# A change to a kernel

A Trainium2 kernel in raw Bass. Each change is traced through the code before it is run; then its result is given, and at the end why.

## The inputs

From the reference program:

~~~python
kernel_name = 'mk_flamingo_gated_d1_seqx_r8_158b79'
~~~

The reference program's inputs, by name, type and shape:

~~~text
x: float32 [4, 256, 256]
ctx_512: float32 [4, 256, 64]
g_xattn: float32 [1]
g_ffn: float32 [1]
L0_xattn_W_k: float32 [64, 64]
L0_xattn_b_k: float32 [64]
L0_xattn_ln_gamma: float32 [256]
L0_xattn_ln_beta: float32 [256]
L0_ffn_gate_weight: float32 [16, 256]
L0_ffn_e_score_correction_bias: float32 [16]
L0_ffn_gate_w: float32 [16, 128, 256]
L0_ffn_up_w: float32 [16, 128, 256]
L0_ffn_down_w: float32 [16, 256, 128]
L0_ffn_sh_gate_w: float32 [256, 256]
L0_ffn_sh_up_w: float32 [256, 256]
L0_ffn_sh_down_w: float32 [256, 256]
~~~

## The kernel

This version passes the check below. Parts that the changes do not touch are left out, as marked.

~~~python
from contextlib import ExitStack
import concourse.bass as bass
from concourse import mybir
F32 = mybir.dt.float32
F32R = mybir.dt.float32r
ALU = mybir.AluOpType
ACT = mybir.ActivationFunctionType
AX = mybir.AxisListType
P = 128
B, S, D = 4, 256, 256
CD = 64
E, FE = 16, 128
FS = 256
GROUPS, TOPK_GROUPS, TOPK = 4, 2, 4
ROUTED_SCALE = 2.5
NT = B * S // P
HALF = 4
HTOK = HALF * P
C = D // P
NSH = FS // P
NF = NSH + E
WCOL = 2 * C * P + D
GU = 2 * C * P
SIM_SCALE = float(D) ** -0.5
LN_EPS, SIM_EPS = 1e-5, 1e-6
# ... lines 26 to 31 stand in the diff
VROW = 2 * S + E + 2
def build(nc, x, xt, wk_aug, ctx_t, ctx_rows, vecs, route_w, w_packed, out):
    x_v = x.rearrange("(t p) d -> p t d", p=P)
    out_v = out.rearrange("(t p) d -> p t d", p=P)
    w_v = w_packed.rearrange("n p c -> p n c")
    weight_rows = nc.dram_tensor("weight_rows", (2 * E, HTOK), F32, kind="Internal").ap()
    with ExitStack() as ctx:
        def sb(name, shape, dt=F32):
            return ctx.enter_context(nc.sbuf_tensor(name, shape, dt))
        def sem(name):
            return ctx.enter_context(nc.semaphore(name))
        bank = [ctx.enter_context(nc.psum_tensor(f"bank{i}", [P, 512], F32)) for i in range(8)]
        gate_ps, up_ps = bank[0:2], bank[2:4]
        acc_ps = [bank[4:6], bank[6:8]]
        square_ps, offset_ps = bank[5], bank[4]
        u_ps = [bank[3], bank[5], bank[5], bank[4]]
        r_ps = [bank[2], bank[3], bank[2], bank[3]]
        sim_ps, scaled_ps = [bank[0], bank[1], bank[6], bank[7]], [bank[6], bank[7]]
        hT_ps = [bank[2], bank[5], bank[6], bank[7]]
        logitT_ps, logit_ps = [bank[4], bank[6]], [bank[5], bank[7]]
        first_row_ps = bank[6]
        ident = sb("ident", [P, P])
        before = sb("before", [P, GROUPS, GROUPS])
        zeros = sb("zeros", [P, HTOK], F32R)
        half_neg = sb("half_neg", [P, 2])
        vec = sb("vec", [P, VROW])
        gamma, beta = vec[:, V_GAMMA:V_GAMMA + S], vec[:, V_BETA:V_BETA + S]
        gates = sb("gates", [P, 2])
        wk = sb("wk", [CD, CA])
# ... lines 61 to 66 stand in the diff
        gw_parts = sb("gw_parts", [P, C, 2 * E], F32R)
        uT = sb("uT", [CA, B, S])
        uT_gamma = sb("uT_gamma", [CA, 2, S])
# ... lines 70 to 76 stand in the diff
        hid = sb("hid", [P, NT, D])
        hT_hi = sb("hT_hi", [P, 2, C, HTOK], F32R)
        hT_lo = sb("hT_lo", [P, 2, C, HTOK], F32R)
        stats = sb("stats", [P, 3, NT, 6])
        meanvar = sb("meanvar", [P, 3, NT, 2])
        var_eps = sb("var_eps", [P, 3, NT])
        rstd = sb("rstd", [P, 3, NT])
        row_eps = sb("row_eps", [P, NT])
        neg_max = sb("neg_max", [P, NT])
        exp_sum = sb("exp_sum", [P, NT])
# ... lines 87 to 107 left out
        w_raw = sb("w_raw", [P, NF, WCOL])
        w_hi, w_lo = sb("w_hi", [P, 2, GU], F32R), sb("w_lo", [P, 2, GU], F32R)
        d_hi, d_lo = sb("d_hi", [P, 3, D], F32R), sb("d_lo", [P, 3, D], F32R)
        w_row = sb("w_row", [P, 2, HTOK])
        weighted = sb("weighted", [P, 2, HTOK])
        act_hi, act_lo = sb("act_hi", [P, 3, HTOK], F32R), sb("act_lo", [P, 3, HTOK], F32R)
        x_in = [sem(f"x_in{b}") for b in range(B)]
        xT_in = [sem(f"xT_in{b}") for b in range(B)]
# ... lines 116 to 121 stand in the diff
        out_done = sem("out_done")
        ident_ready, consts_ready = sem("ident_ready"), sem("consts_ready")
# ... lines 124 to 130 stand in the diff
        var_ready, rstd_ready = sem("var_ready"), sem("rstd_ready")
        def per_batch(name):
# ... lines 133 to 139 stand in the diff
        hThi_ready, hTlo_ready = per_batch("hThi_ready"), per_batch("hTlo_ready")
        gwhi_ready, gwlo_ready = sem("gwhi_ready"), sem("gwlo_ready")
        logitT_done, logitT_ready = sem("logitT_done"), sem("logitT_ready")
        logit_done, route_logit_ready, score_ready = sem("logit_done"), sem("route_logit_ready"), sem("score_ready")
        weights_ready, blk_ready, first_row_done = sem("weights_ready"), sem("blk_ready"), sem("first_row_done")
        hi_gu, hi_d = sem("hi_gu"), sem("hi_d")
        lo_gu, lo_d = sem("lo_gu"), sem("lo_d")
        gate_done, up_done, down_done = sem("gate_done"), sem("up_done"), sem("down_done")
        silu_done, weighted_done = sem("silu_done"), sem("weighted_done")
        act_done, acthi_done, actlo_done = sem("act_done"), sem("acthi_done"), sem("actlo_done")
        res_ready = sem("res_ready")
        block = ctx.enter_context(nc.Block())
        def tiles(b):
            return (2 * b, 2 * b + 1)
# ... lines 154 to 161 left out
        def each_step(eng, step, between):
            for k in range(2 * NF):
                step(k, k % 2)
                for piece in between.get(k, ()):
                    piece()
        def store(eng, first, last):
            eng.dma_start(out_v[:, first:last, :], x1[:, first:last, :]).then_inc(out_done, 16)
# ... lines 169 to 177 stand in the diff
                rows = weight_rows[h * E:(h + 1) * E, :].rearrange("(c n) (t q k) -> c q (n t) k", c=2, q=4, k=32)
                for c in range(2):
# ... lines 180 to 191 stand in the diff
            load_x(1)
            load_slice(0, 0)
            load_slice(1, 1)
# ... lines 195 to 198 left out
            ahead = 8
            for n in range(2, ahead):
                sp.wait_ge(w_in[n % 2], 16 * (n // 2))
# ... lines 202 to 226 stand in the diff
            for t in (4, 6):
                sp.wait_ge(res_ready, t + 1)
                store(sp, t, t + 1)
            sp.wait_ge(out_done, 16 * 6)
        @block.gpsimd
        def _(pool):
            nc.gpsimd.memset(half_neg[:], -0.5).then_inc(consts_ready, 1)
# ... lines 234 to 237 left out
            nc.gpsimd.memset(before[:], 0.0).then_inc(consts_ready, 1)
# ... lines 239 to 244 left out
            def root(layer, b):
                roots[0] += 1
                pool.wait_ge(var_ready, roots[0])
                t = slice(2 * b, 2 * b + 2)
                nc.gpsimd.tensor_tensor(rstd[:, layer, t], var_eps[:, layer, t], half_neg[:], ALU.pow)\
                  .then_inc(rstd_ready, 1)
            def low_gu(k):
                pool.wait_ge(hi_gu, k + 1)
                nc.gpsimd.tensor_tensor(w_lo[:, k % 2, :], w_raw[:, k % NF, 0:GU], w_hi[:, k % 2, :].bitcast(F32),
                                        ALU.subtract).then_inc(lo_gu, 1)
            def low_d(k):
                pool.wait_ge(hi_d, k + 1)
                nc.gpsimd.tensor_tensor(d_lo[:, k % 3, :], w_raw[:, k % NF, GU:WCOL], d_hi[:, k % 3, :].bitcast(F32),
                                        ALU.subtract).then_inc(lo_d, 1)
            def step(k, par):
                if k + 2 < 2 * NF:
                    low_gu(k + 2)
# ... lines 262 to 295 stand in the diff
                if k >= 2:
                    act.wait_ge(up_done, k - 1)
                nc.scalar.copy(w_hi[:, k % 2, :], w_raw[:, k % NF, 0:GU]).then_inc(hi_gu, 1)
            def high_d(k):
                if k >= 3:
                    act.wait_ge(down_done, k - 2)
                nc.scalar.copy(d_hi[:, k % 3, :], w_raw[:, k % NF, GU:WCOL]).then_inc(hi_d, 1)
# ... lines 303 to 308 left out
            def offset_copy(b):
                act.wait_ge(offset_done, b + 1)
                nc.scalar.activation(square[:, b, CD:CA], offset_ps[0:CA, 0:1], ACT.Copy,
                                     scale=-1.0 / S if b < 2 else 1.0 / S).then_inc(offset_ready, 1)
            def u_copy(b):
                act.wait_ge(u_done, b + 1)
                nc.scalar.copy(uT[:, b, :], u_ps[b][0:CA, 0:S]).then_inc(u_ready, 1)
# ... lines 316 to 326 stand in the diff
                               hT_ps[b][:, :].rearrange("p (c t) -> p c t", c=C)).then_inc(hThi_ready[b], 1)
            def logitT_copy(h):
                act.wait_ge(logitT_done, h + 1)
                nc.scalar.copy(logitT[:, h, :], logitT_ps[h][0:2 * E, :]).then_inc(logitT_ready, 1)
            def logit_exp(h):
                act.wait_ge(route_logit_ready, h + 1)
                nc.scalar.activation(inv_score[:, h, :, :], route_logit[:, h, :, :], ACT.Exp, scale=-1.0)\
                  .then_inc(score_ready, 1)
            def step(k, par):
                act.wait_ge(gate_done, k + 1)
                routed = not shared_or_late(k)
                if not routed and k >= 2:
                    act.wait_ge(act_done, k - 1)
                nc.scalar.activation(gate_ps[par][:, :] if routed else weighted[:, par, :], gate_ps[par][:, :], ACT.Silu)\
                  .then_inc(silu_done, 1)
                if k in table_change:
                    table_change[k]()
# ... lines 344 to 380 stand in the diff
                store(act, t, t + 1)
        @block.vector
        def _(dve):
            order = [0]
            def mark(ins):
                order[0] += 1
                ins.then_inc(dve_order, 1)
                return order[0]
            def link(ins):
                dve.wait_ge(dve_order, mark(ins))
# ... lines 391 to 397 left out
            def copy_square():
                dve.wait_ge(square_done, 1)
                nc.vector.tensor_copy(square[:], square_ps[0:CA, 0:CA].unsqueeze(1).to_broadcast([CA, B + 1, CA]))\
                  .then_inc(square_ready, 1)
# ... lines 402 to 406 left out
            def normalise(layer, b, n_root, source, dst, ready):
                dve.wait_ge(rstd_ready, n_root)
                for t in tiles(b):
                    nc.vector.tensor_scalar(dst[:, t, :], source[:, t, :], meanvar[:, layer, t, 0:1],
                                            rstd[:, layer, t:t + 1], ALU.subtract, ALU.mult).then_inc(ready[b], 1)
            def x_stats(b):
                dve.wait_ge(x_in[b], 16)
                ts = mean_var(0, b, lambda t: xs[:, t, :])
                link(nc.vector.tensor_scalar(row_eps[:, ts], meanvar[:, 0, ts, 1], ROW_EPS, ROW_EPS * LN_EPS,
                                             ALU.mult, ALU.add))
            def columns(ps, t):
                return ps[:, (t % 2) * S:(t % 2 + 1) * S]
            def sim_stats(b):
                dve.wait_ge(sim_done[b], 1)
                ts = mean_var(1, b, lambda t: columns(sim_ps[b], t))
                nc.vector.tensor_tensor(var_eps[:, 1, ts], meanvar[:, 1, ts, 1], row_eps[:, ts], ALU.add)\
# ... lines 423 to 446 stand in the diff
            def attention_scale(b):
                ts = slice(2 * b, 2 * b + 2)
                dve.wait_ge(exp_ready[b], 2)
                link(nc.vector.reciprocal(exp_rec[:, ts], exp_sum[:, ts]))
                nc.vector.tensor_scalar(attn_scale[:, ts], exp_rec[:, ts], gates[:, 0:1], None, ALU.mult)\
                  .then_inc(scale_ready[b], 1)
            def residual(b):
                dve.wait_ge(scale_ready[b], 1)
                for t in tiles(b):
                    nc.vector.scalar_tensor_tensor(x1[:, t, :], prob[:, t, :], attn_scale[:, t:t + 1], xs[:, t, :],
                                                   ALU.mult, ALU.add).then_inc(x1_ready[b], 1)
            def x1_stats(b):
                dve.wait_ge(x1_ready[b], 2)
                ts = mean_var(2, b, lambda t: x1[:, t, :])
                nc.vector.tensor_scalar(var_eps[:, 2, ts], meanvar[:, 2, ts, 1], LN_EPS, None, ALU.add)\
                  .then_inc(var_ready, 1)
            def hidden_low(b):
                dve.wait_ge(hThi_ready[b], 1)
                cols = slice(b % 2 * S, (b % 2 + 1) * S)
# ... lines 466 to 474 stand in the diff
                    nc.vector.tensor_tensor(weighted[:, par, :], gate_ps[par][:, :], w_row[:, par, :], ALU.mult)\
# ... lines 476 to 504 stand in the diff
                dve.wait_ge(logit_done, h + 1)
                both = logit_ps[h][:, 0:HALF * 2 * E].rearrange("p (t r e) -> p t e r", r=2, e=E)
                nc.vector.tensor_reduce(route_logit[:, h, :, :], both, AX.X, ALU.add).then_inc(route_logit_ready, 1)
            def score_groups(h):
                dve.wait_ge(score_ready, h + 1)
                bias = vec[:, V_BIAS:V_BIAS + E].unsqueeze(1).to_broadcast([P, HALF, E])
                link(nc.vector.tensor_scalar(inv_score[:, h], inv_score[:, h], 1.0, None, ALU.add))
                link(nc.vector.reciprocal(score[:, HALF * h:HALF * h + HALF, :], inv_score[:, h]))
                link(nc.vector.tensor_tensor(choice[:], score[:, HALF * h:HALF * h + HALF, :], bias, ALU.add))
                nc.vector.tensor_tensor(pairs[:, :, 0:3], member[:, :, 0:3], member[:, :, 1:4], ALU.add)
                nc.vector.tensor_tensor(pairs[:, :, 3:5], member[:, :, 0:2], member[:, :, 2:4], ALU.add)
                link(nc.vector.tensor_tensor(pairs[:, :, 5:6], member[:, :, 0:1], member[:, :, 3:4], ALU.add))
                link(nc.vector.tensor_reduce(gscore[:].rearrange("p t g -> p (t g)"), pairs[:], AX.X, ALU.max))
# ... lines 518 to 540 left out
            def pick_experts(h):
# ... lines 542 to 547 left out
                ins = nc.vector.tensor_tensor(w_tok[:, h, :, :].rearrange("p e t -> p t e"), pick_w[:],
                                              w_rec[:].unsqueeze(2).to_broadcast([P, HALF, E]), ALU.mult)
                ins.then_inc(weights_ready, 1)
# ... lines 551 to 553 left out
            def result(b):
                dve.wait_ge(down_done, summed(b))
# ... lines 556 to 609 stand in the diff
            result(2)
            result(3)
        @block.tensor
        def _(pe):
            def squared():
                pe.wait_ge(wk_in, 16)
                nc.tensor.matmul(square_ps[0:CA, 0:CA], wk[:], wk[:], start=True, stop=True).then_inc(square_done, 1)
            def offset(b):
                if b < 2:
                    pe.wait_ge(sum_dve, b + 1)
                else:
# ... lines 621 to 632 stand in the diff
                    pe.wait_ge(mid_act, b - 1)
                if b == 2:
                    pe.wait_ge(u_ready, 2)
                nc.tensor.matmul(u_ps[b][0:CA, 0:S], square[:, b, :], cT_mid[:, b, :], start=True, stop=True)\
                  .then_inc(u_done, 1)
            def gathered(b):
                pe.wait_ge(xT_in[b], 16)
                pe.wait_ge((rows0_in, rows1_in, rows_in, rows_in)[b], 16)
                if b == 1:
                    pe.wait_ge(u_ready, 1)
                if b >= 2:
                    pe.wait_ge(r_ready, b - 1)
                for c in range(C):
                    last = nc.tensor.matmul(r_ps[b][0:CA, 0:S], rows[:, b, c, :], xT[:, b, c, :],
                                            start=(c == 0), stop=(c == C - 1), skip_group_check=True)
                last.then_inc(r_done, 1)
            def transposes(b, dst, source, ready, done):
                for i, t in enumerate(tiles(b)):
                    pe.wait_ge(ready[b], i + 1)
                    for c in range(C):
                        last = nc.tensor.transpose(dst[b][:, c * S + i * P:c * S + (i + 1) * P],
                                                   source[:, t, c * P:(c + 1) * P], ident[:])
                last.then_inc(done[b], 1)
# ... lines 656 to 661 stand in the diff
                last.then_inc(sim_done[b], 1)
            def similarity_gamma(b):
                pe.wait_ge(u_gamma_ready, b + 1)
# ... lines 665 to 673 stand in the diff
                    pe.wait_ge(hThi_ready[b], 1)
                pe.wait_ge(gwlo_ready, 1)
                pe.wait_ge(u_ready, B)
# ... lines 677 to 680 left out
                for i, (c, m) in enumerate(moving):
# ... lines 682 to 684 left out
                    last = nc.tensor.matmul(logitT_ps[h][0:2 * E, :], gw_parts[:, c, :], m[:, h, c, :],
                                            start=(i == 0), stop=(i == len(moving) - 1))
                last.then_inc(logitT_done, 1)
            def route_back(h):
                pe.wait_ge(logitT_ready, h + 1)
                for t in range(HALF):
                    last = nc.tensor.transpose(logit_ps[h][:, t * 2 * E:(t + 1) * 2 * E],
                                               logitT[:, h, t * P:(t + 1) * P], ident[0:2 * E, 0:2 * E])
                last.then_inc(logit_done, 1)
# ... lines 694 to 725 left out
            def early_up(k, b):
                pe.wait_ge(hTlo_ready[0], 1)
                if k == 1:
                    pe.wait_ge(r_ready, 4)
                return early(k, up_ps[k], C * P, b)
            def gate_up(k, par, half):
                pe.wait_ge(hi_gu, k + 1)
                moving = [(hT_hi[:, half, c, :], hT_lo[:, half, c, :]) for c in range(C)]
                if k >= 2:
                    pe.wait_ge(act_done, k - 1)
                if k < 2:
                    early_gate(k, 1).then_inc(gate_done, 1)
                    if k == 0:
                        route(0)
                    else:
# ... lines 741 to 750 stand in the diff
                pe.wait_ge(hi_d, k + 1)
                pe.wait_ge(lo_d, k + 1)
                for s, toks in enumerate(spans(k)):
                    span = range(toks.start // P, toks.stop // P)
                    pe.wait_ge(acthi_done, k + (s + 1))
                    for t in span:
                        acc = acc_ps[half][t // 2][:, t % 2 * D:(t % 2 + 1) * D]
                        own = slice(t * P, (t + 1) * P)
# ... lines 759 to 762 left out
                    pe.wait_ge(actlo_done, k + (s + 1))
                    for t in span:
                        acc = acc_ps[half][t // 2][:, t % 2 * D:(t % 2 + 1) * D]
                        own = slice(t * P, (t + 1) * P)
                        last = nc.tensor.matmul(acc, act_lo[:, par, own], d_hi[:, par, :], start=False, stop=True,
                                                skip_group_check=True)
                    last.then_inc(down_done, 1)
            def step(k, par):
                gate_up(k, par, k // NF)
                if k >= 2:
# ... lines 773 to 821 stand in the diff
def kernel(x, ctx_512, g_xattn, g_ffn, L0_xattn_W_k, L0_xattn_b_k, L0_xattn_ln_gamma, L0_xattn_ln_beta,
           L0_ffn_gate_weight, L0_ffn_e_score_correction_bias, L0_ffn_gate_w, L0_ffn_up_w, L0_ffn_down_w,
# ... lines 824 to 838 left out
    ctx_rows = np.concatenate([arr(ctx_512), np.ones((B, S, 1), np.float32)], axis=2)
# ... lines 840 to 859 left out
~~~

## The check

Each version is built for the chip and then run in the instruction-level simulator with its race detector on. The run must end, and the outputs must be finite and agree with the reference within bounds. A version can fail by a data race, a semaphore race, a deadlock, NaN or inf, wrong values, a read of memory that it has not written, or a refusal by the build. The simulator fills memory that was never written with NaN and refuses most reads of bytes that still belong to an earlier tile.

## Change 1, to the kernel above

~~~diff
--- before.py
+++ after.py
@@ -26,6 +26,7 @@
 CA = CD + 1
 ROW_EPS = SIM_EPS / SIM_SCALE ** 2 * S ** 2
 PEN = float(2.0 ** 127)
+BIG = 3.0e38
 OUT_OF_GROUP = -PEN / 2
 WEIGHTED_LAST = (NSH, NSH + 1)
 V_GAMMA, V_BETA, V_BIAS, V_GATES = 0, S, 2 * S, 2 * S + E
@@ -61,6 +62,9 @@
         cT = sb("cT", [CA, B, S])
         cT_mid = sb("cT_mid", [CA, B, S])
         ctx_sum = sb("ctx_sum", [CA, B])
+        gamma_key = sb("gamma_key", [CA, S])
+        beta_neg = sb("beta_neg", [P, S])
+        table = sb("table", [P, 2])
         rows = sb("rows", [P, B, C, CA])
         square = sb("square", [CA, B + 1, CA])
         gw = sb("gw", [P, C, E])
@@ -70,7 +74,7 @@
         rT = sb("rT", [CA, B, S])
         xs = sb("xs", [P, NT, D])
         xT = sb("xT", [P, B, C, S])
-        scaled = sb("scaled", [P, HALF, S])
+        scaled = sb("scaled", [P, NT, S])
         logit = sb("logit", [P, NT, S])
         prob = sb("prob", [P, NT, S])
         x1 = sb("x1", [P, NT, D])
@@ -116,6 +120,7 @@
         wk_in, vec_in, gw_in = sem("wk_in"), sem("vec_in"), sem("gw_in")
         cT0_in, cT1_in, cT_in = sem("cT0_in"), sem("cT1_in"), sem("cT_in")
         rows0_in, rows1_in, rows_in = sem("rows0_in"), sem("rows1_in"), sem("rows_in")
+        gamma_in, gamma_neg = sem("gamma_in"), sem("gamma_neg")
         w_in = [sem(f"w_in{i}") for i in range(2)]
         row_in = [sem(f"row_in{i}") for i in range(2)]
         rows_out = [sem(f"rows_out{c}") for c in range(2)]
@@ -124,7 +129,7 @@
         gates_ready, zeros_ready, warm_done = sem("gates_ready"), sem("zeros_ready"), sem("warm_done")
         square_done, square_ready = sem("square_done"), sem("square_ready")
         sum_dve, sum_act, mid_dve, mid_act = sem("sum_dve"), sem("sum_act"), sem("mid_dve"), sem("mid_act")
-        offset_done, offset_ready = sem("offset_done"), sem("offset_ready")
+        offset_done, offset_ready, offset0_ready = sem("offset_done"), sem("offset_ready"), sem("offset0_ready")
         u_done, u_ready, u_gamma_ready = sem("u_done"), sem("u_ready"), sem("u_gamma_ready")
         r_done, r_ready = sem("r_done"), sem("r_ready")
         dve_order = sem("dve_order")
@@ -133,7 +138,7 @@
             return [sem(f"{name}{b}") for b in range(B)]
         sim_done, sim_read = per_batch("sim_done"), per_batch("sim_read")
         logit_ready = per_batch("logit_ready")
-        scaled_done = sem("scaled_done")
+        scaled_done, scaled_read = sem("scaled_done"), sem("scaled_read")
         scale_ready, x1_ready = per_batch("scale_ready"), per_batch("x1_ready")
         max_ready, exp_ready = per_batch("max_ready"), per_batch("exp_ready")
         hid_ready, hT_done = per_batch("hid_ready"), per_batch("hT_done")
@@ -169,9 +174,9 @@
         @block.sync
         def _(sp):
             def load_slice(n, par):
-                sp.dma_start(w_raw[:, bass.ds(n, 1), :], w_v[:, bass.ds(n, 1), :]).then_inc(w_in[par], 16)
+                sp.dma_start(w_raw[:, n, :], w_v[:, n, :]).then_inc(w_in[par], 16)
             def load_row(row, par):
-                sp.dma_start(w_row[:, par, :], weight_rows[bass.ds(row, 1), :].partition_broadcast(P)
+                sp.dma_start(w_row[:, par, :], weight_rows[row:row + 1, :].partition_broadcast(P)
                              .rearrange("p o t -> p (o t)")).then_inc(row_in[par], 16)
             def write_rows(h):
                 sp.wait_ge(blk_ready, h + 1)
@@ -180,12 +185,9 @@
                     sp.dma_start(rows[c], w_blk[:, h, 32 * c:32 * c + 32]).then_inc(rows_out[c], 16)
             def load_x(b):
                 sp.dma_start(xs[:, 2 * b:2 * b + 2, :], x_v[:, 2 * b:2 * b + 2, :]).then_inc(x_in[b], 16)
-            def load_rows(first, last, landed):
-                sp.dma_start(rows[:, first:last, :, :].rearrange("p b c e -> p b (c e)"), ctx_rows[:, first:last, :])\
-                  .then_inc(landed, 16)
             def load_xT(b):
                 sp.dma_start(xT[:, b, :, :].rearrange("p c t -> p (c t)"), xt[b]).then_inc(xT_in[b], 16)
-            load_rows(0, 1, rows0_in)
+            sp.dma_start(cT[:, 0, :], ctx_t[:, 0, :]).then_inc(cT0_in, 16)
             load_xT(0)
             load_x(0)
             load_xT(1)
@@ -202,25 +204,23 @@
                 load_slice(n, n % 2)
             write_rows(0)
             sp.wait_ge(rows_out[0], 16)
-            load_row(1, 1)
-            sp.wait_ge(rows_out[1], 16)
-            with sp.Fori(ahead // 2, NF // 2) as j:
-                for s in range(2):
-                    sp.wait_ge(w_in[s], 16 * j)
-                    load_slice(2 * j + s, s)
-                    sp.wait_ge(act_done, 2 * j + (s + 1 - ahead + NSH))
-                    load_row(2 * j + (s + 2 - ahead), s)
-            with sp.Fori(NF // 2, NF // 2 + (E - 2 - (NF - ahead)) // 2) as j:
-                for s in range(2):
-                    sp.wait_ge(act_done, 2 * j + (s + 1 - ahead + NSH))
-                    load_row(2 * j + (s + 2 - ahead), s)
+            for r in (1, 2):
+                load_row(r, r % 2)
+            for r in range(3, E):
+                n = r + ahead - 3
+                if n < NF:
+                    sp.wait_ge(w_in[n % 2], 16 * (n // 2))
+                    load_slice(n, n % 2)
+                if r == E // 2:
+                    sp.wait_ge(rows_out[1], 16)
+                sp.wait_ge(actlo_done, r - 1 + NSH)
+                load_row(r, r % 2)
             write_rows(1)
             for c in range(2):
                 sp.wait_ge(rows_out[c], 32)
-            with sp.Fori(E // 2, E) as j:
-                for s in range(2):
-                    sp.wait_ge(act_done, 2 * j + (s - 1 + 2 * NSH))
-                    load_row(2 * j + s, s)
+            for r in range(E, 2 * E):
+                sp.wait_ge(actlo_done, r - 1 + (NSH if r < E + 2 else 2 * NSH))
+                load_row(r, r % 2)
             for b in range(2):
                 sp.wait_ge(res_ready, 2 * b + 2)
                 store(sp, 2 * b, 2 * b + 2)
@@ -262,34 +262,39 @@
                 low_d(k)
             def u_times_gamma(b):
                 pool.wait_ge(u_ready, b + 1)
-                nc.gpsimd.tensor_tensor(uT_gamma[:, b, :], uT[:, b, :], gamma[0:CA, :], ALU.mult)\
+                nc.gpsimd.tensor_tensor(uT_gamma[:, b, :], uT[:, b, :], gamma_key[:], ALU.mult)\
                   .then_inc(u_gamma_ready, 1)
-            pool.wait_ge(vec_in, 16)
+            pool.wait_ge(gamma_neg, 1)
             u_times_gamma(0)
+            root(1, 0)
             u_times_gamma(1)
-            root(1, 0)
             root(1, 1)
+            low_gu(0)
+            root(2, 0)
             pool.wait_ge(gwhi_ready, 1)
             nc.gpsimd.tensor_tensor(gw_parts[:, :, E:2 * E], gw[:], gw_parts[:, :, 0:E].bitcast(F32), ALU.subtract)\
               .then_inc(gwlo_ready, 1)
-            low_gu(0)
             low_gu(1)
-            root(2, 0)
             root(2, 1)
-            pool.wait_ge(hid_ready[1], 2)
-            root(1, 2)
-            each_step(pool, step, {2: [lambda: root(1, 3)], 8: [lambda: root(2, 2)], 10: [lambda: root(2, 3)]})
+            each_step(pool, step, {2: [lambda: root(1, 2)], 3: [lambda: root(1, 3)], 9: [lambda: root(2, 2)], 11: [lambda: root(2, 3)]})
         @block.scalar
         def _(act):
             def load_context(first, last, landed):
                 act.dma_start(cT[:, first:last, :], ctx_t[:, first:last, :]).then_inc(landed, 16)
+            def load_rows(first, last, landed):
+                act.dma_start(rows[:, first:last, :, :].rearrange("p b c e -> p b (c e)"), ctx_rows[:, first:last, :])\
+                   .then_inc(landed, 16)
             act.dma_start(wk[:], wk_aug).then_inc(wk_in, 16)
-            load_context(0, 1, cT0_in)
+            load_rows(0, 1, rows0_in)
+            act.dma_start(gamma_key[:], vecs[:, V_GAMMA:V_GAMMA + S].partition_broadcast(CA).rearrange("p o v -> p (o v)"))\
+               .then_inc(gamma_in, 16)
+            act.wait_ge(consts_ready, 1)
+            nc.scalar.activation(table[:], half_neg[:], ACT.Exp)
             load_context(1, 2, cT1_in)
-            act.dma_start(rows[:, 1, :, :].rearrange("p c e -> p (c e)"), ctx_rows[:, 1, :]).then_inc(rows1_in, 16)
+            load_rows(1, 2, rows1_in)
             act.dma_start(vec[:], vecs.partition_broadcast(P).rearrange("p o v -> p (o v)")).then_inc(vec_in, 16)
             load_context(2, B, cT_in)
-            act.dma_start(rows[:, 2:B, :, :].rearrange("p b c e -> p b (c e)"), ctx_rows[:, 2:B, :]).then_inc(rows_in, 16)
+            load_rows(2, B, rows_in)
             act.dma_start(gw[:], route_w.rearrange("(c p) e -> p c e", p=P)).then_inc(gw_in, 16)
             def high_gu(k):
                 act.wait_ge(w_in[k % 2], 16 * (k % NF // 2) + 16)
@@ -316,11 +321,17 @@
             def r_copy(b):
                 act.wait_ge(r_done, b + 1)
                 nc.scalar.copy(rT[:, b, :], r_ps[b][0:CA, 0:S]).then_inc(r_ready, 1)
+            def scale_rows(b):
+                act.wait_ge(rstd_ready, b + 1)
+                for i, t in enumerate(tiles(b)):
+                    act.wait_ge(scaled_done, 2 * b + i + 1)
+                    nc.scalar.activation(scaled[:, t, :], scaled_ps[b][:, i * S:(i + 1) * S], ACT.Identity,
+                                         scale=rstd[:, 1, t:t + 1]).then_inc(scaled_read, 1)
             def softmax_exp(b):
-                act.wait_ge(max_ready[b], 1)
-                for t in tiles(b):
+                for i, t in enumerate(tiles(b)):
+                    act.wait_ge(max_ready[b], i + 1 if b < 2 else 1)
                     nc.scalar.activation(prob[:, t, :], logit[:, t, :], ACT.Exp, bias=neg_max[:, t:t + 1],
-                                         accum_out=exp_sum[:, t:t + 1]).then_inc(exp_ready[b], 1)
+                                         scale=-1.0 if b < 2 else 1.0, accum_out=exp_sum[:, t:t + 1]).then_inc(exp_ready[b], 1)
             def hidden_high(b):
                 act.wait_ge(hT_done[b], 1)
                 nc.scalar.copy(hT_hi[:, b // 2, :, b % 2 * S:(b % 2 + 1) * S],
@@ -344,37 +355,38 @@
                 if k + 2 < 2 * NF:
                     high_gu(k + 2)
                 high_d(k)
-            table_change = {6: lambda: (softmax_exp(2), softmax_exp(3)), 15: lambda: logit_exp(1)}
-            offset_copy(0)
+            table_change = {7: lambda: (softmax_exp(2), softmax_exp(3)), 16: lambda: logit_exp(1)}
+            u_copy(0)
             r_copy(0)
-            u_copy(0)
             offset_copy(1)
+            r_copy(1)
             u_copy(1)
-            r_copy(1)
+            scale_rows(0)
+            softmax_exp(0)
+            high_gu(0)
             act.wait_ge(vec_in, 16)
             nc.scalar.activation(gates[:], vec[:, V_GATES:V_GATES + 2], ACT.Tanh).then_inc(gates_ready, 1)
+            scale_rows(1)
+            act.wait_ge(gw_in, 16)
+            nc.scalar.copy(gw_parts[:, :, 0:E], gw[:]).then_inc(gwhi_ready, 1)
+            r_copy(2)
+            r_copy(3)
+            high_gu(1)
+            softmax_exp(1)
+            hidden_high(0)
             act.wait_ge(cT_in, 16)
             centre_context(2)
+            offset_copy(2)
             centre_context(3)
-            act.wait_ge(gw_in, 16)
-            nc.scalar.copy(gw_parts[:, :, 0:E], gw[:]).then_inc(gwhi_ready, 1)
-            softmax_exp(0)
-            offset_copy(2)
-            high_gu(0)
-            r_copy(2)
-            r_copy(3)
             u_copy(2)
+            hidden_high(1)
             offset_copy(3)
             u_copy(3)
-            high_gu(1)
-            hidden_high(0)
-            softmax_exp(1)
-            hidden_high(1)
             logitT_copy(0)
             logit_exp(0)
             each_step(act, step, {
-                12: [lambda: hidden_high(2), lambda: hidden_high(3)],
-                13: [lambda: logitT_copy(1)],
+                13: [lambda: hidden_high(2), lambda: hidden_high(3)],
+                14: [lambda: logitT_copy(1)],
             })
             for t in (5, 7):
                 act.wait_ge(res_ready, t + 1)
@@ -423,24 +435,24 @@
                   .then_inc(var_ready, 1)
             def sim_scale(b):
                 for t in tiles(b):
-                    nc.vector.tensor_tensor(scaled[:, t - HALF, :], columns(sim_ps[b], t), gamma, ALU.mult)\
+                    nc.vector.tensor_tensor(scaled[:, t, :], columns(sim_ps[b], t), gamma, ALU.mult)\
                       .then_inc(sim_read[b], 1)
             def row_logits(b, n_root):
-                if b < 2:
-                    dve.wait_ge(scaled_done, b + 1)
-                else:
-                    dve.wait_ge(sim_read[b], 2)
+                dve.wait_ge(sim_read[b], 2)
                 dve.wait_ge(rstd_ready, n_root)
                 for t in tiles(b):
-                    of = columns(scaled_ps[b], t) if b < 2 else scaled[:, t - HALF, :]
-                    ins = nc.vector.scalar_tensor_tensor(logit[:, t, :], of, rstd[:, 1, t:t + 1], beta,
-                                                         ALU.mult, ALU.add)
-                    ins.then_inc(sim_read[b] if b < 2 else logit_ready[b], 1)
+                    nc.vector.scalar_tensor_tensor(logit[:, t, :], scaled[:, t, :], rstd[:, 1, t:t + 1], beta,
+                                                   ALU.mult, ALU.add).then_inc(logit_ready[b], 1)
             def row_max(b):
-                dve.wait_ge(sim_read[b] if b < 2 else logit_ready[b], 2)
+                dve.wait_ge(logit_ready[b], 2)
                 ts = slice(2 * b, 2 * b + 2)
                 nc.vector.tensor_reduce(neg_max[:, ts], logit[:, ts, :], AX.X, ALU.max, negate=True)\
                   .then_inc(max_ready[b], 1)
+            def sim_logits_negative(b):
+                for i, t in enumerate(tiles(b)):
+                    dve.wait_ge(scaled_read, 2 * b + i + 1)
+                    nc.vector.tensor_tensor_reduce(logit[:, t, :], scaled[:, t, :], beta_neg[:], 1.0, BIG, ALU.add, ALU.min,
+                                                   neg_max[:, t:t + 1]).then_inc(max_ready[b], 1)
             def sim_logits(b, n_root):
                 row_logits(b, n_root)
                 row_max(b)
@@ -466,9 +478,27 @@
                 nc.vector.tensor_tensor(hT_lo[:, b // 2, :, cols], hT_ps[b][:, :].rearrange("p (c t) -> p c t", c=C),
                                         hT_hi[:, b // 2, :, cols].bitcast(F32), ALU.subtract)\
                   .then_inc(hTlo_ready[b], 1)
+            def weighted_late(k, par):
+                ins = nc.vector.tensor_tensor(weighted[:, par, :], up_ps[par][:, :], weighted[:, par, :], ALU.mult)
+                ins.then_inc(act_done, 1)
+                dve.wait_ge(act_done, k + 1)
+            def late_parts(k):
+                par, own = k % 2, k % 3
+                if k == NSH:
+                    dve.wait_ge(first_row_done, 1)
+                    row = first_row_ps[:, :]
+                else:
+                    dve.wait_ge(row_in[par], 16)
+                    row = w_row[:, par, :]
+                if k >= 3:
+                    dve.wait_ge(down_done, k - 2)
+                nc.vector.tensor_tensor(act_hi[:, own, :], row, weighted[:, par, :], ALU.mult).then_inc(acthi_done, 1)
+                link(nc.vector.tensor_tensor(weighted[:, par, :], row, weighted[:, par, :], ALU.mult))
+                dve.wait_ge(acthi_done, k + 1)
+                nc.vector.tensor_tensor(act_lo[:, own, :], weighted[:, par, :], act_hi[:, own, :].bitcast(F32),
+                                        ALU.subtract).then_inc(actlo_done, 1)
             def step(k, par):
                 dve.wait_ge(silu_done, k + 1)
-                late = k in WEIGHTED_LAST
                 if not shared_or_late(k):
                     routed = k + (1 - NSH if k < NF else 1 - 2 * NSH)
                     dve.wait_ge(row_in[par], 8 * (routed - (1 - par)))
@@ -476,29 +506,23 @@
                       .then_inc(weighted_done, 1)
                     dve.wait_ge(weighted_done, routed - len(WEIGHTED_LAST))
                 dve.wait_ge(up_done, k + 1)
+                if k in WEIGHTED_LAST:
+                    weighted_late(k, par)
+                    return
                 own = k % 3
                 if k >= 3:
                     dve.wait_ge(down_done, k - 2)
-                if late:
-                    link(nc.vector.tensor_tensor(weighted[:, par, :], up_ps[par][:, :], weighted[:, par, :], ALU.mult))
-                    if k == NSH:
-                        dve.wait_ge(first_row_done, 1)
-                        row = first_row_ps[:, :]
-                    else:
-                        dve.wait_ge(row_in[par], 16)
-                        row = w_row[:, par, :]
-                else:
-                    row = up_ps[par][:, :]
+                up = up_ps[par]
                 for toks in spans(k):
-                    nc.vector.tensor_tensor(act_hi[:, own, toks], row[:, toks], weighted[:, par, toks], ALU.mult)\
+                    nc.vector.tensor_tensor(act_hi[:, own, toks], up[:, toks], weighted[:, par, toks], ALU.mult)\
                       .then_inc(acthi_done, 1)
                 for toks in spans(k):
-                    nc.vector.tensor_tensor(up_ps[par][:, toks], row[:, toks], weighted[:, par, toks], ALU.mult)\
+                    nc.vector.tensor_tensor(up[:, toks], up[:, toks], weighted[:, par, toks], ALU.mult)\
                       .then_inc(act_done, 1)
                 for s, toks in enumerate(spans(k)):
                     dve.wait_ge(acthi_done, k + (s + 1))
                     dve.wait_ge(act_done, k + (s + 1))
-                    nc.vector.tensor_tensor(act_lo[:, own, toks], up_ps[par][:, toks],
+                    nc.vector.tensor_tensor(act_lo[:, own, toks], up[:, toks],
                                             act_hi[:, own, toks].bitcast(F32), ALU.subtract).then_inc(actlo_done, 1)
             member = choice[:].rearrange("p t (g m) -> p (t g) m", g=GROUPS)
             def add_logits(h):
@@ -556,54 +580,56 @@
                 for i, t in enumerate(tiles(b)):
                     nc.vector.scalar_tensor_tensor(x1[:, t, :], acc_ps[b // 2][b % 2][:, i * D:(i + 1) * D], gates[:, 1:2],
                                                    x1[:, t, :], ALU.mult, ALU.add).then_inc(res_ready, 1)
-            nc.vector.memset(zeros[:].bitcast(F32), 0.0).then_inc(zeros_ready, 1)
-            copy_square()
+            nc.vector.memset(zeros[:, 0:P].bitcast(F32), 0.0).then_inc(zeros_ready, 1)
+            nc.vector.memset(zeros[:, P:HTOK].bitcast(F32), 0.0).then_inc(zeros_ready, 1)
             dve.wait_ge(cT0_in, 16)
             centre_context(0)
+            copy_square()
+            dve.wait_ge(gamma_in, 16)
+            nc.vector.tensor_scalar(gamma_key[:], gamma_key[:], -1.0, None, ALU.mult).then_inc(gamma_neg, 1)
+            dve.wait_ge(offset_done, 1)
+            nc.vector.tensor_scalar(square[:, 0, CD:CA], offset_ps[0:CA, 0:1], -1.0 / S, None, ALU.mult)\
+              .then_inc(offset0_ready, 1)
             dve.wait_ge(cT1_in, 16)
             centre_context(1)
             x_stats(0)
-            sim_stats(0)
             x_stats(1)
             dve.wait_ge(vec_in, 16)
-            sim_logits(0, 1)
+            link(nc.vector.tensor_scalar(beta_neg[:], beta, -1.0, None, ALU.mult))
+            sim_stats(0)
+            sim_logits_negative(0)
             sim_stats(1)
             dve.wait_ge(gates_ready, 1)
             attention_scale(0)
             residual(0)
             x1_stats(0)
-            row_logits(1, 2)
+            sim_logits_negative(1)
             normalise(2, 0, 3, x1, hid, hid_ready)
-            row_max(1)
-            hidden_low(0)
             attention_scale(1)
             residual(1)
+            hidden_low(0)
             x1_stats(1)
             x_stats(2)
             normalise(2, 1, 4, x1, hid, hid_ready)
-            sim_stats(2)
-            sim_scale(2)
             hidden_low(1)
-            x_stats(3)
             dve.wait_ge(consts_ready, 2 + 2 * GROUPS - 1)
-            add_logits(0)
-            score_groups(0)
             each_step(dve, step, {
-                0: [rank_groups, mask_groups],
-                1: [lambda: pick_experts(0)],
-                2: [lambda: sim_stats(3), lambda: sim_scale(3)],
-                4: [lambda: sim_logits(2, 5)],
-                5: [lambda: sim_logits(3, 6)],
-                7: [lambda: attention_scale(2), lambda: residual(2)],
-                8: [lambda: x1_stats(2)],
-                9: [lambda: attention_scale(3), lambda: residual(3)],
-                10: [lambda: x1_stats(3)],
-                11: [lambda: normalise(2, 2, 7, x1, hid, hid_ready), lambda: normalise(2, 3, 8, x1, hid, hid_ready)],
-                12: [lambda: hidden_low(2), lambda: hidden_low(3)],
-                14: [lambda: add_logits(1)],
-                15: [lambda: score_groups(1), rank_groups],
-                16: [mask_groups],
-                17: [lambda: pick_experts(1)],
+                0: [],
+                1: [lambda: add_logits(0), lambda: score_groups(0), rank_groups, mask_groups, lambda: pick_experts(0)],
+                2: [lambda: sim_stats(2), lambda: sim_scale(2)],
+                3: [lambda: late_parts(2), lambda: x_stats(3), lambda: sim_stats(3), lambda: late_parts(3)],
+                4: [lambda: sim_scale(3)],
+                5: [lambda: sim_logits(2, 5)],
+                6: [lambda: sim_logits(3, 6)],
+                8: [lambda: attention_scale(2), lambda: residual(2)],
+                9: [lambda: x1_stats(2)],
+                10: [lambda: attention_scale(3), lambda: residual(3)],
+                11: [lambda: x1_stats(3)],
+                12: [lambda: normalise(2, 2, 7, x1, hid, hid_ready), lambda: normalise(2, 3, 8, x1, hid, hid_ready)],
+                13: [lambda: hidden_low(2), lambda: hidden_low(3)],
+                15: [lambda: add_logits(1)],
+                16: [lambda: score_groups(1), rank_groups],
+                17: [mask_groups, lambda: pick_experts(1)],
                 NF + 1: [lambda: result(0)],
                 NF + 2: [lambda: result(1)],
             })
@@ -621,12 +647,17 @@
                     pe.wait_ge(sum_act, b - 1)
                 if b == 0:
                     pe.wait_ge(square_ready, 1)
+                elif b == 1:
+                    pe.wait_ge(offset0_ready, 1)
                 else:
-                    pe.wait_ge(offset_ready, b)
+                    pe.wait_ge(offset_ready, b - 1)
                 nc.tensor.matmul(offset_ps[0:CA, 0:1], square[0:CD, B, :], ctx_sum[0:CD, b:b + 1], start=True, stop=True)\
                   .then_inc(offset_done, 1)
             def projected(b):
-                pe.wait_ge(offset_ready, b + 1)
+                if b == 0:
+                    pe.wait_ge(offset0_ready, 1)
+                else:
+                    pe.wait_ge(offset_ready, b)
                 if b < 2:
                     pe.wait_ge(mid_dve, b + 1)
                 else:
@@ -656,6 +687,8 @@
             def similarity(b):
                 pe.wait_ge(r_ready, b + 1)
                 pe.wait_ge(u_ready, b + 1)
+                if b >= 2:
+                    pe.wait_ge(scaled_read, 2 * (b - 1))
                 for i in range(2):
                     last = nc.tensor.matmul(sim_ps[b][:, i * S:(i + 1) * S], rT[:, b, i * P:(i + 1) * P], uT[:, b, :],
                                             start=True, stop=True)
@@ -665,9 +698,10 @@
                 for i in range(2):
                     last = nc.tensor.matmul(scaled_ps[b][:, i * S:(i + 1) * S], rT[:, b, i * P:(i + 1) * P],
                                             uT_gamma[:, b, :], start=True, stop=True)
-                last.then_inc(scaled_done, 1)
+                    last.then_inc(scaled_done, 1)
             def hidden(b):
-                pe.wait_ge(sim_read[b], 2)
+                if b >= 2:
+                    pe.wait_ge(sim_read[b], 2)
                 transposes(b, hT_ps, hid, hid_ready, hT_done)
             def route(h):
                 for b in (2 * h, 2 * h + 1):
@@ -741,10 +775,10 @@
                         route_back(0)
                     early_up(k, 1).then_inc(up_done, 1)
                     return
-                midway = first_row if k == NSH + 1 else None
+                midway = first_row if k == NSH + 2 else None
                 product(k, gate_ps[par][:, :], 0, moving, par, midway).then_inc(gate_done, 1)
                 if k >= 2:
-                    pe.wait_ge(actlo_done, k - 1)
+                    pe.wait_ge(act_done if k - 2 in WEIGHTED_LAST else actlo_done, k - 1)
                 product(k, up_ps[par][:, :], C * P, moving, par).then_inc(up_done, 1)
             def down(k):
                 par, half, start = k % 3, k // NF, k % NF == 0
@@ -773,49 +807,53 @@
                     if k % NF == 2:
                         pe.wait_ge(score_ready, k // NF + 1)
                     down(k - 2)
-            def keep_warm(n, spare):
+            def keep_warm(n, spare, cols=HTOK):
                 for i in range(n):
-                    last = nc.tensor.matmul(spare[:, :], zeros[:, 0:P], zeros[:], start=True, stop=True)
+                    last = nc.tensor.matmul(spare[:, 0:cols], zeros[:, 0:P], zeros[:, 0:cols], start=True, stop=True)
                 last.then_inc(warm_done, 1)
             pe.wait_ge(zeros_ready, 1)
-            keep_warm(5, bank[7])
+            keep_warm(3, bank[7], P)
+            pe.wait_ge(zeros_ready, 2)
+            keep_warm(4, bank[7])
             squared()
-            keep_warm(5, bank[7])
+            keep_warm(2, bank[7])
             offset(0)
+            keep_warm(2, bank[7])
+            projected(0)
+            keep_warm(1, bank[7])
             gathered(0)
-            projected(0)
-            keep_warm(2, bank[7])
             offset(1)
-            projected(1)
             similarity(0)
             gathered(1)
-            keep_warm(3, bank[7])
+            projected(1)
             similarity_gamma(0)
+            keep_warm(1, bank[7])
             similarity(1)
-            offset(2)
             similarity_gamma(1)
-            keep_warm(2, bank[2])
+            pe.wait_ge(var_ready, 1)
+            keep_warm(2, bank[0])
             gathered(2)
             gathered(3)
-            projected(2)
-            offset(3)
-            projected(3)
-            pe.wait_ge(sim_read[0], 2)
-            keep_warm(4, bank[0])
+            keep_warm(9, bank[0])
             pe.wait_ge(ident_ready, 2)
             pe.wait_ge(r_ready, 3)
             hidden(0)
-            similarity(2)
+            keep_warm(2, bank[0])
             early_gate(0, 0)
             early_up(0, 0)
+            offset(2)
             early_gate(1, 0)
+            projected(2)
+            early_up(1, 0)
             hidden(1)
-            similarity(3)
-            early_up(1, 0)
+            offset(3)
+            similarity(2)
+            projected(3)
             each_step(pe, step, {
-                12: [lambda: hidden(2), lambda: hidden(3)],
-                13: [lambda: route(1)],
-                14: [lambda: route_back(1)],
+                0: [lambda: similarity(3)],
+                13: [lambda: hidden(2), lambda: hidden(3)],
+                14: [lambda: route(1)],
+                15: [lambda: route_back(1)],
             })
             down(2 * NF - 2)
             down(2 * NF - 1)
~~~

### Trace

1. Hunks in order.
 - Constant BIG = 3.0e38 added.
 - SBUF: gamma_key [65,256], beta_neg [128,256], table [128,2]; scaled grows from 4 to 8 tiles.
 - Semaphores gamma_in, gamma_neg, offset0_ready, scaled_read.
 - SP: Python-unrolled row and slice loads, gated on actlo_done; cT batch 0 moves to SP, rows batch 0 to ACT.
 - Pool: u_times_gamma reads gamma_key; the places of the roots among the other work change.
 - ACT: a dummy Exp into table, scale_rows, softmax_exp with scale -1 for b<2, new order.
 - DVE: sim_logits_negative, weighted_late and late_parts for k=2,3, offset 0 scaling, zeros memset in two parts.
 - PE: offset and projected waits, similarity wait on scaled_read, first_row in step 4's slot (k == NSH+2), keep_warm sizes.

2. Space. New bytes per partition: gamma_key 1024, beta_neg 1024, table 8, scaled +4096, about 6.0 KiB. Printed large tensors: w_raw 18 x 768 x 4 = 55296; hT_hi and hT_lo 8192 each; w_hi, w_lo 4096 each; d_hi, d_lo 3072 each; act_hi, act_lo 6144 each; w_row and weighted 4096 each; xs, xT, logit, prob, x1, hid, scaled 8192 each, 57344 in all. These reach about 164 KiB. With cT, cT_mid, uT, rT at 4096 each, about 16 KiB, and rows 4 x 2 x 65 x 4 = 2080, uT_gamma 2048, zeros 2048, vec about 2.1 KiB, square 1300, before and ident under 1 KiB, the printed sum stays near 190 KiB. Lines 87 to 107 are left out, so the total cannot be closed; the Trainium skill gives about 208 KiB usable.

3. SP rows. Does a row load overwrite w_row while DVE reads it? Row r goes to slot r%2. Row 1 is used at k=3 (slot 1), row 2 at k=4 (slot 0). Row 0 comes from first_row_ps. For r=3 the wait is actlo_done >= 4, meaning k=0..3 finished with one increment each when spans has one element; row 1's reader is late_parts(3), whose actlo is the fourth. It closes. r=4: actlo_done >= 5 covers k=4, the reader of row 2. r=15: >= 16, so k=15 (row 13, slot 1) is the sixteenth. Row 16 in the second half is used at k=20: for k >= NF, routed = k+1-4 = k-3, so k=20 gives routed 17 and row 16. Slot 0's previous row 14 is used at k=16, needing count 17; the wait is 15+2 = 17. Row 17 reuses row 15, used at k=17: wait 18. Row 18 reuses row 16 at k=20, needing 21; wait 17+4 = 21. All are exact.

4. row_in values. For k=4: routed = 4+1-2 = 3, par 0, wait 8*(3-1) = 16 on row_in[0], and row 2 is its first load. k=5: routed 4, par 1, wait 32; rows 1 and 3 landed. k=20: routed 17, par 0: 8*16 = 128, eighth load in slot 0: rows 2,4,...,16 are eight. k=3 late: row_in[1] >= 16, row 1. Could a wait at 16 be met when row 3's increments are already due? Row 3 waits for actlo_done 4, after late_parts(3). It closes.

5. Slices. r=3 loads n=8, ..., r=12 loads n=17, each waiting w_in[n%2] >= 16*(n//2), so one DMA per semaphore is in flight. ACT's high_gu(k) waits 16*(k % NF // 2)+16; k=8 waits 80, the fifth on w_in[0]. Does the slice load now depend on a row that ACT holds up? r=3 waits for actlo 4, i.e. step 3's late_parts, before slice 8. Needed at k+2=8, step 6. No cycle. For r=8, rows_out[1] >= 16 comes earlier than load of row 8, and rows 0..7 belong to chunk 0: the row layout "(c n)" with c=2 puts rows 0..7 in c=0. Rows 1 and 2 need only rows_out[0]. It closes. The second write_rows(1) targets rows 16..31, disjoint from half 0.

6. write_rows(1) waits blk_ready 2, produced after pick_experts(1), at step 17. Weights for half 1 first matter at k=20. PE's step for k=18,19 needs nothing from it. No cycle.

7. weighted_late, k=2. step(2): silu_done >= 3, up_done >= 3, then weighted[0] = up_ps[0] * weighted[0], act_done increments, wait act_done >= 3. Since spans count one for early k, act_done is 3 after k=0,1,2. late_parts(2) runs in between[3], after step(3). step(3) writes weighted[1]. Does ACT's silu(4) overwrite weighted[0] before late_parts(2) reads it? Silu at k=4: routed is true, so output is gate_ps[0], not weighted. Next writer of weighted[0] is DVE step(4), queued after between[3]. Does it wait for late_parts(2)? Late_parts' final act_lo reads weighted[0]; step(4) writes weighted[0] after. Same engine, WAR, which needs a covering wait: the `dve_order` waits of `x_stats(3)` and `late_parts(3)`, which come between, cover the read. Late_parts(2) is followed by x_stats(3) and late_parts(3). It closes.

8. PE in step 3: gate_up(3) then down(1). Step 4: gate_up(4) waits act_done >= 3 (given), product with midway first_row (k == NSH+2 = 4), then up waits act_done >= 3 as k-2=2 is in WEIGHTED_LAST. Then down(2) waits acthi_done >= 3 from late_parts(2), which waits first_row_done. late_parts(2) is DVE's between[3]; first_row is in PE's gate product of step 4, which needs act_done >= 3 (DVE step 2) and hi_gu >= 5, lo_gu (ACT at step 2, Pool). ACT high_gu(4) runs in its step(2), with up_done >= 3. No loop. Does first_row depend on weights from pick_experts(0)? That is in DVE between[1], before between[3]. The weights_ready wait is presumably in first_row, left out. It closes.

9. first_row_ps is bank[6], which is also acc_ps[1][0], hT_ps[2], sim_ps[2], scaled_ps[0], logitT_ps[1]. similarity(2) writes bank 6 before the loop; sim_stats(2) and sim_scale(2) read it on DVE in between[2]. first_row in PE step 4: what orders PE's write after sim_scale(2)'s reads? gate_up(4) waits act_done >= 3, which is DVE step(2), before between[2]. Before it, in the old order, first_row came at k=3 with similarity(2) read before the loop. What else waits on sim_read[2]? hidden(2) does, at step 13. PE's step 4 also needs hi_gu >= 5 and lo_gu; ACT's step 2 waits on gate_done, act_done, w_in and up_done, none of them raised by DVE's between[2]. So midway's order rests on the first_row body.

10. first_row's body sits in lines 694 to 725, left out and unchanged by the diff. Printed waits before it in step 4: act_done >= 3, hi_gu >= 5, and in step 3, up(3) waited actlo_done >= 2 and down(1). down(1) needs hi_d 2, lo_d 2, acthi 2 and actlo 2. PE in step 3 has no wait on DVE's between[2]. With weights: pick_experts(0) finishes in between[1]. If first_row waits only for weights_ready, it is met before sim_scale(2). The old code ordered sim_stats(2) and sim_scale(2) ahead of score_groups(0) and pick_experts(0), so a weights wait covered bank 6; the new order inverts this: pick in between[1], sim_stats(2) in between[2]. A sim_read[2] wait inside first_row would cover it, but the diff would not have needed one before.

11. How close is the race? After DVE step(2)'s act_done, DVE runs sim_stats(2): wait sim_done, two bn-type passes over 256 columns, then sim_scale(2) of two tiles, about 2 µs. PE meanwhile runs gate_up(3)'s up product, down(1), then gate of step 4, with first_row midway. gate(4) also waits act_done 3, then half a product. A happens-before detector needs an edge. Edges from DVE after sim_scale(2) to PE before first_row: DVE step(3) comes after; its act_done is 4, awaited only at k=5. rstd: sim_stats(2) increments var_ready, Pool root(1,2) at Pool's between[2], which follows low_gu(4). PE's lo_gu wait for step 4 is met earlier. Sim_scale's sim_read[2] has no printed PE wait before step 13. No printed edge orders them.

12. Other places. similarity(3) in PE between[0] writes bank 7 (sim_ps[3]); scaled_ps[1] reads by ACT are covered by scaled_read >= 4; logit_ps[1] is later; down(18)'s half 1 is later. offset(2) writes bank 4 after early_up; logitT_ps[0] and u_ps[3] share bank 4: route waits u_ready B. BIG min reduction with scale 1.0: neg_max = min(-logit) = -max, and Exp(-1*logit + neg_max) is right. gamma_key negation matches beta_neg. The table Exp reads half_neg after consts_ready 1, yet the order among consts increments from one engine is in queue order. gamma_key DMA waits: DVE gamma_in, Pool gamma_neg. scale_rows waits rstd b+1: root(1,0), then root(1,1): the DVE var_ready order is sim_stats(0), sim_stats(1), x1_stats(0), x1_stats(1), then 2, 3, matching roots.

13. Forecast. The matter met first is bank[6]: first_row, the PE write in step 4, against sim_stats(2) and sim_scale(2) on DVE in between[2], which now come after pick_experts(0), with no printed wait ordering them. It is a PSUM data race, unless the unseen first_row waits on sim_read[2]. Everything else traced closes.

Verdict before the run: it fails with a data race (chance of passing: 42 in 100).

### Result

The version failed with a data race.

~~~text
PsumBankConflict: PSUM bank conflict (core 0): Activation READ(bank6) and the earlier PE WRITE(bank6) both use PSUM bank 6, partitions 0-31, and nothing orders them: the earlier instruction is PE instruction #25 and engine Activation is only synchronized with PE instructions through #24.
Prior Instruction I-1453 :  PE Matmult out=[dt.float32@bank6_set+256:[[512, 128], [1, 256]]] in=[dt.float32@uT_gamma_set:[[512, 65], [1, 256]], dt.float32@rT_set+128:[[1024, 65], [1, 128]]] start_tensor_calc=True stop_tensor_calc=True tile_size=(128, 128) tile_position=(0, 0)  update:S[scaled_done]++1
Current Instruction I-383 : ACT Activation wait:S[scaled_done]>=1 out=[dt.float32@scaled_set:[[2048, 128], [1, 256]]] in=[dt.float32@bank6_set:[[512, 128], [1, 256]], 0, dt.float32@rstd_set+8:[[24, 128], [1, 1]], 0] func=ActivationFunctionType.Identity  update:S[scaled_read]++1
~~~

## Trying a fix

ACT I-383 reads bank6 columns 0 to 255 after scaled_done>=1, while PE I-1453 writes columns 256 to 511. The change indents `last.then_inc(scaled_done, 1)` into the loop, so `scale_rows` starts after one matmul; the collision rule covers the whole bank. It must wait for both: `2 * b + 2`. The same slip of bank order: `hidden(1)` overwrites bank[5] without waiting for `u_copy(2)`, as `similarity(2)` moved behind it; `first_row`, if gated on weights only, could write bank[6] before `sim_scale(2)` has read it. Waits on u_ready 3 and sim_read[2] close these. Also, `logit_exp(0)` precedes ACT's loop, but its `add_logits(0)` now follows DVE's `step(1)`, which needs silu_done 2: a deadlock. The exp has to follow ACT's `step(1)`.

~~~diff
--- before.py
+++ after.py
@@ -325,5 +325,5 @@
                 act.wait_ge(rstd_ready, b + 1)
                 for i, t in enumerate(tiles(b)):
-                    act.wait_ge(scaled_done, 2 * b + i + 1)
+                    act.wait_ge(scaled_done, 2 * b + 2)
                     nc.scalar.activation(scaled[:, t, :], scaled_ps[b][:, i * S:(i + 1) * S], ACT.Identity,
                                          scale=rstd[:, 1, t:t + 1]).then_inc(scaled_read, 1)
@@ -384,6 +384,6 @@
             u_copy(3)
             logitT_copy(0)
-            logit_exp(0)
             each_step(act, step, {
+                1: [lambda: logit_exp(0)],
                 13: [lambda: hidden_high(2), lambda: hidden_high(3)],
                 14: [lambda: logitT_copy(1)],
@@ -701,4 +701,6 @@
                     last.then_inc(scaled_done, 1)
             def hidden(b):
+                if b == 1:
+                    pe.wait_ge(u_ready, 3)
                 if b >= 2:
                     pe.wait_ge(sim_read[b], 2)
@@ -777,4 +779,6 @@
                     return
                 midway = first_row if k == NSH + 2 else None
+                if k == NSH + 2:
+                    pe.wait_ge(sim_read[2], 2)
                 product(k, gate_ps[par][:, :], 0, moving, par, midway).then_inc(gate_done, 1)
                 if k >= 2:
~~~

Both matmuls of a scaled bank now finish before ACT reads it. `u_copy(2)` needs only PE work ahead of `hidden(1)`, and `sim_scale(2)` only PE work ahead of step 4, so neither new wait makes a cycle. The moved exp precedes `down(0)` on its score_ready wait and supplies `score_groups(0)`. No space is added. The remaining risk is another bank order or count in the left-out bodies of `early`, `first_row` or `pick_experts`. Chance of passing: 77 in 100.

The patched version passed the check.

The run confirms the patch as a whole, not on a chip. Waiting for `2 * b + 2` cures the reported fault but gives up starting on the first tile early. No run tested the other three hunks alone; the `first_row` wait guesses at a left-out body. The forecast's "only PE work" leaves out the other engines: `u_copy(2)` also follows `cT_in` and `softmax_exp(1)`, and `sim_scale(2)` follows DVE's `step(2)`, which needs ACT's silu; neither makes a cycle.

## Why change 1 failed

The deciding rule comes from the Trainium skill's PSUM page: two engines on one bank and quadrant must be ordered whatever the address, disjoint columns included. Before the change one increment followed both matmuls of a batch, so its reader could not start while that bank was still being written. A chip would be harmed where the accesses overlap: the page measured collisions as an error with wrong reads.

The trace in hindsight. The trace forecast the right kind of failure by a wrong cause: the reported pair is `scaled_ps[0]` in bank 6, not `first_row` against `sim_scale(2)`. Step 1's list omits the per-matmul `scaled_done` increment. Step 12 checked `scaled_read` for bank 7 but not ACT's first read against the second matmul.

Step 13's "Everything else traced closes" is too wide. By the printed lines, `hidden(1)` had no wait for `u_copy(2)` on bank 5, and ACT's `logit_exp(0)` waited for an `add_logits(0)` that DVE reaches only after ACT's first steps. No run showed either alone, as the first message came before them.

Step 5 has one order wrong. In SP's loop, `load_slice(n, n % 2)` stands before the `actlo_done` wait of the same `r`. Slice 8 at r=3 is therefore issued before the wait for 4, and slice 9 is the first that follows it.

Steps 9 to 11 rested on the left-out body of `first_row`. The patched version adds a wait there, so its pass does not tell whether that order was already covered. Step 2 left its space total open; the build went through. Its sums are also in the wrong unit: the large tensors come to 163,840 bytes, which is 160 KiB and not 164, and the printed total of about 190,000 bytes is near 186 KiB.

To carry over. When a semaphore increment is moved from after a group of matmuls to after each one, check that the matmuls still to come write a different PSUM bank, or other quadrants of it, than the released reader reads, or make the reader wait for the whole group; disjoint columns of one bank do not separate them.
